# A change to a kernel

A Trainium2 kernel in raw Bass. Each change is traced through the code before it is run; then its result is given, and at the end why.

## The inputs

From the reference program:

~~~python
kernel_name = 'mk_conv_seq_d2_conv_nchw384_r4_236d52'
~~~

The reference program's inputs, by name, type and shape:

~~~text
x: float32 [32, 96, 16, 16]
L0_conv_qkv_w: float32 [96, 288]
L0_conv_qkv_b: float32 [288]
L0_conv_proj_w: float32 [96, 96]
L0_conv_proj_b: float32 [96]
L0_conv_rel_bias: float32 [225, 12]
L0_conv_norm1_g: float32 [96]
L0_conv_norm1_b: float32 [96]
L0_conv_norm2_g: float32 [96]
L0_conv_norm2_b: float32 [96]
L0_conv_fc1_w: float32 [96, 384]
L0_conv_fc1_b: float32 [384]
L0_conv_fc2_w: float32 [384, 96]
L0_conv_fc2_b: float32 [96]
L1_conv_ln_g: float32 [96, 16, 16]
L1_conv_ln_b: float32 [96, 16, 16]
L1_conv_wq_p: float32 [8, 12, 12]
L1_conv_bq_p: float32 [8, 12]
L1_conv_wq_d: float32 [96, 1, 3, 3]
L1_conv_bq_d: float32 [96]
L1_conv_wk_p: float32 [8, 12, 12]
L1_conv_bk_p: float32 [8, 12]
L1_conv_wk_d: float32 [96, 1, 3, 3]
L1_conv_bk_d: float32 [96]
L1_conv_wv_p: float32 [8, 12, 12]
L1_conv_bv_p: float32 [8, 12]
L1_conv_wv_d: float32 [96, 1, 3, 3]
L1_conv_bv_d: float32 [96]
L1_conv_alpha: float32 [8]
L1_conv_w_f: float32 [96, 96]
L1_conv_b_f: float32 [96]
~~~

## The kernel

This version passes the check below. Parts that the changes do not touch are left out, as marked.

~~~python
from contextlib import ExitStack
import numpy as np
import concourse.bass as bass
from concourse import mybir
ALU = mybir.AluOpType
ACT = mybir.ActivationFunctionType
AX_X = mybir.AxisListType.X
F32 = mybir.dt.float32
B, C, H, W = 32, 96, 16, 16
N = H * W
HEADS, HD = 12, 8
WS, SS = 8, 4
WN = WS * WS
GROUP = 4
NG = HEADS // GROUP
PAIRS = 2
HP = HEADS // 2
BANK_HP = 512 // 128
SC = HEADS * WN
VC = HD + 1
HID = 4 * C
HT = HID // 128
REL = 2 * WS - 1
NH2, HC = 8, 12
HALF_C = C // 2
TILE_HEADS = 4
ROUNDS = NH2 // TILE_HEADS
EPS = 1e-5
SCALE = HD ** -0.5
PADW = W + 2
SIDE = 3
TAPS = SIDE * SIDE
# ... lines 33 to 38 stand in the diff
BLOCKED = -1e30
def need(engine, semaphore, count):
    if isinstance(count, int) and count <= 0:
        return
    engine.wait_ge(semaphore, count)
def led_image_loop(engine, step, tail=1, between=None):
    step(-2, -1, 0)
    if between:
        between()
    step(-1, -1, 1)
    image_loop(engine, step, tail)
def image_loop(engine, step, tail=1, lead=1, between=None, start=0):
    for half in range(lead):
        for par in range(2):
            if half * 2 + par >= start:
                step(half * 2 + par, half, par)
        if between:
            between(half)
    with engine.Fori(lead, B // 2 - tail) as i:
        step(i * 2, i, 0)
        step(i * 2 + 1, i, 1)
    for half in range(B // 2 - tail, B // 2):
        step(half * 2, half, 0)
        step(half * 2 + 1, half, 1)
def real(t):
    return not isinstance(t, int) or 0 <= t < B
# ... lines 65 to 68 left out
def is_image(t, other):
    return isinstance(t, int) and t == other
def build(nc, a):
    ctx = ExitStack()
    with ctx:
        def sb(name, shape, dt=F32):
            return ctx.enter_context(nc.sbuf_tensor(name, shape, dt))
        def sem(name):
            return ctx.enter_context(nc.semaphore(name))
        stream = sb("stream", [C, B * N])
        ident = sb("ident", [128, 128])
        center = sb("center", [C, C])
        average = sb("average", [C, C])
        w = {name: sb(name, shape) for name, shape in (
            ("fc1", [C, HID]), ("fc2", [128, HT, C]), ("fc1_b", [128, HT]), ("fc2_b", [C, 1]),
# ... lines 84 to 87 left out
        weights_in = sem("weights_in")
        zeroed_final = sem("zeroed_final")
        with ExitStack() as p1:
            window_attention(nc, p1, a, sem, stream, ident, center, average, w, weights_in, zeroed_final)
        mixed = sb("mixed", [C, B * N])
        stats = sb("stats", [C, B, 6])
        with ExitStack() as p2:
            mlp(nc, p2, sem, stream, mixed, stats, center, average, w)
        with ExitStack() as p3:
# ... lines 97 to 104 stand in the diff
    loads = [
        (w["fc1"][:, :], a["L0_conv_fc1_w"]),
        (w["fc2"][:, :, :], a["L0_conv_fc2_w"].rearrange("(k p) c -> p k c", p=128)),
        (w["fc2_b"][:, :], column("L0_conv_fc2_b")),
# ... lines 109 to 116 left out
    for k, n in enumerate("qkv"):
# ... lines 118 to 123 left out
    loads += [(w["alpha"][h * HC:(h + 1) * HC, :],
               a["L1_conv_alpha"][h:h + 1].rearrange("(b a) -> b a", a=1).to_broadcast((HC, 1))) for h in range(NH2)]
    return loads
def window_attention(nc, ctx, a, sem, stream, ident, center, average, w_late, weights_in, zeroed_final):
    def sb(name, shape, dt=F32):
        return ctx.enter_context(nc.sbuf_tensor(name, shape, dt))
    def bank(name, count=1):
        return ctx.enter_context(nc.psum_tensor(name, [128, count, 512], F32))
    head_mask = sb("head_mask", [C, GROUP])
    shift_mask = sb("shift_mask", [128, PAIRS, WN])
    rel_rows = sb("rel_rows", [128, WN, HEADS])
    bias = sb("bias", [128, PAIRS, SC])
    w_in = sb("w_in", [C, 3 * C])
    w_qkv = sb("w_qkv", [C, 3 * C])
    w_proj = sb("w_proj", [C, C])
    cols = sb("cols", [C, 6])
    b_q = sb("b_q", [C, 1])
# ... lines 141 to 147 stand in the diff
    rstd = sb("rstd", [C, N])
# ... lines 149 to 155 stand in the diff
    recip = sb("recip", [128, HEADS])
    heads_out = sb("heads_out", [128, C])
    out_t = sb("out_t", [C, 2, N])
    ps_scores = bank("ps_scores", NG)
    ps_probs = bank("ps_probs", 2)
    ps_out = bank("ps_out")
    ps_a = bank("ps_a")
    ps_b = bank("ps_b")
    centred = ps_a[0:C, 0, 0:N]
    ps_var = ps_a[0:C, 0, N:2 * N]
    ps_k = ps_a[0:C, 0, 0:N]
# ... lines 167 to 173 stand in the diff
    second_in = sem("second_in")
    rel_in = sem("rel_in")
# ... lines 176 to 189 stand in the diff
    def _(sp):
        def column(name):
            return a[name].rearrange("(c a) -> c a", a=1)
        normalising = ((center[:, :], a["c_center"]), (average[:, :], a["c_average"]))
        first = ((w_in[:, :], a["L0_conv_qkv_w"]),
                 (cols[:, 0:1], column("L0_conv_norm1_g")), (cols[:, 1:2], column("L0_conv_norm1_b")),
# ... lines 196 to 222 stand in the diff
        for upper in range(2):
            for y in range(WS):
                runs = bass.AP(table.tensor, y * REL * HEADS, [[HEADS, WS], [REL * HEADS, WS], [1, WS * HEADS]])
# ... lines 226 to 232 stand in the diff
        nc.gpsimd.memset(w_late["final"][:, :], 0.0).then_inc(zeroed_final, 1)
        nc.gpsimd.memset(v_blocks[:, :, :, :, :, :, :], 0.0).then_inc(zeroed, 1)
        nc.gpsimd.memset(eps[:, :], EPS).then_inc(zeroed, 1)
        pool.wait_ge(zeroed, 2)
        for e in range(2):
            for par in range(2):
                nc.gpsimd.memset(v_blocks[64 * e:64 * e + 64, par, :, :, :, e, HD:VC], 1.0).then_inc(zeroed, 1)
        def subtract_peak(t, p):
            u = t * 2 + p
            pool.wait_ge(s["peak_ready"], u + 1)
            sc = scores[:, p, :].rearrange("p (h m) -> p h m", m=WN)
            nc.gpsimd.tensor_tensor(sc, sc, peak[:, p, :].unsqueeze(2).to_broadcast((128, HEADS, WN)),
                                    ALU.subtract).then_inc(s["shifted"], 1)
        def step(t, half, par):
            subtract_peak(t, 0)
            subtract_peak(t, 1)
        image_loop(pool, step)
    @block.scalar
    def _(act):
        def square(t):
            act.wait_ge(s["centred_ready"], t + 1)
            need(act, s["var_ready"], t)
            nc.scalar.activation(squares[:, :], centred, ACT.Square).then_inc(s["squares_ready"], 1)
        def inverse_deviation(t):
            act.wait_ge(s["var_ready"], t + 1)
# ... lines 258 to 264 stand in the diff
                act.wait_ge(set_up, 5)
            act.wait_ge(s["q_ready"], t + 1)
            need(act, s["scores_ready"], t * 2)
            nc.scalar.activation(q_sb[:, :], ps_q, ACT.Identity, bias=b_q[:, 0:1], scale=SCALE).then_inc(s["q_copied"], 1)
# ... lines 269 to 278 stand in the diff
            nc.scalar.activation(scores[:, p, :], scores[:, p, :], ACT.Exp).then_inc(s["probs_ready"], 1)
        def copy_turned(t, p):
            u = t * 2 + p
            for b, cols_b in enumerate((slice(0, 512), slice(512, SC))):
                act.wait_ge(s["turned"], u * 2 + b + 1)
                need(act, s["pv_ready"], u)
                nc.scalar.copy(probs_t[:, cols_b], ps_probs[:, b, 0:cols_b.stop - cols_b.start]).then_inc(s["turned_copied"], 1)
# ... lines 286 to 292 stand in the diff
            if real(t):
                copy_ot(t, 0, par)
            if real(t + 2):
                square(t + 2)
            if real(t):
                copy_turned(t, 1)
            if real(t + 2):
                inverse_deviation(t + 2)
            if real(t + 1):
                exponent(t + 1, 0)
            if real(t + 2):
                copy_q(t + 2)
            if real(t):
                copy_ot(t, 1, par)
            if real(t + 1):
                copy_turned(t + 1, 0)
            if real(t + 2):
                copy_v(t + 2, par)
            if real(t + 1):
                exponent(t + 1, 1)
        led_image_loop(act, step)
    @block.vector
    def _(dve):
        def set_up_rest():
            dve.wait_ge(second_in, 16 * SECOND)
            dve.wait_ge(pe_set, 4)
            nc.vector.tensor_tensor(b_proj[:, :], ps_out[0:C, 0, 0:1], cols[:, 5:6], ALU.add).then_inc(set_up, 1)
            dve.wait_ge(rel_in, 16 * 2 * WS)
            for p in range(PAIRS):
                nc.vector.tensor_tensor(bias[:, p, :].rearrange("p (h m) -> p h m", m=WN),
                                        rel_rows[:, ::-1, :].rearrange("p m h -> p h m"),
# ... lines 324 to 340 stand in the diff
            nc.vector.scalar_tensor_tensor(out=k_blocks[:, :, :], in0=ps_k.unsqueeze(1).to_broadcast((C, GROUP, N)),
                                           scalar=b_k[:, 0:1],
                                           in1=head_mask[:, :].unsqueeze(2).to_broadcast((C, GROUP, N)),
                                           op0=ALU.add, op1=ALU.mult).then_inc(s["k_copied"], 1)
        def add_bias(t, p):
# ... lines 346 to 348 left out
            nc.vector.tensor_tensor(scores[:, p, :].rearrange("p (g c) -> p g c", g=NG),
                                    ps_scores[:, :, 0:GROUP * WN],
                                    bias[:, p, :].rearrange("p (g c) -> p g c", g=NG), ALU.add).then_inc(s["biased"], 1)
            dve.wait_ge(s["biased"], u + 1)
            need(dve, s["shifted"], u - 1)
            nc.vector.tensor_reduce(peak[:, p, :], scores[:, p, :].rearrange("p (h m) -> p h m", m=WN),
                                    AX_X, ALU.max).then_inc(s["peak_ready"], 1)
# ... lines 356 to 373 stand in the diff
            nc.vector.scalar_tensor_tensor(out=dst, in0=ps_proj, scalar=b_proj[:, 0:1], in1=dst,
                                           op0=ALU.add, op1=ALU.add).then_inc(s["residual_done"], 1)
        def step(t, half, par):
            if real(t + 1):
# ... lines 378 to 385 stand in the diff
                weigh_heads(t, 1)
            if real(t + 1):
                add_bias(t + 1, 1)
            if real(t + 2):
# ... lines 390 to 396 stand in the diff
        nc.vector.tensor_tensor(b_q[:, :], ps_out[0:C, 0, 0:1], cols[:, 2:3], ALU.add).then_inc(set_up, 1)
        nc.vector.tensor_tensor(b_k[:, :], ps_out[0:C, 0, 1:2], cols[:, 3:4], ALU.add).then_inc(set_up, 1)
        nc.vector.tensor_tensor(b_v[:, :], ps_out[0:C, 0, 2:3], cols[:, 4:5], ALU.add).then_inc(set_up, 1)
        dve.wait_ge(set_up, 3)
        nc.vector.tensor_scalar(b_q[:, :], b_q[:, :], SCALE, None, ALU.mult).then_inc(set_up, 1)
        led_image_loop(dve, step, tail=2, between=set_up_rest)
        add_residual(B - 1)
    @block.tensor
    def _(pe):
        def fold_q_k_v():
            pe.wait_ge(consts_in, 16 * FIRST)
            for k in range(3):
                nc.tensor.matmul(ps_out[0:C, 0, k:k + 1], w_in[:, k * C:(k + 1) * C], cols[:, 1:2],
                                 start=True, stop=True, skip_group_check=True).then_inc(pe_set, 1)
        def fold_v():
            pe.wait_ge(second_in, 16 * SECOND)
            pe.wait_ge(set_up, 4)
# ... lines 414 to 420 stand in the diff
        def spread(t):
            pe.wait_ge(s["squares_ready"], t + 1)
            nc.tensor.matmul(ps_var, average[:, :], squares[:, :], start=True, stop=True).then_inc(s["var_ready"], 1)
# ... lines 424 to 438 stand in the diff
                                      start=True, stop=True, skip_group_check=True)
            mm.then_inc(s["v_ready"], 1)
        def score(t, p):
            u = t * 2 + p
# ... lines 443 to 445 left out
            for g in range(NG):
                ch = slice(32 * g, 32 * g + 32)
                for w in range(2):
                    tokens = slice((2 * p + w) * WN, (2 * p + w + 1) * WN)
                    q, k = q_sb[ch, tokens], k_blocks[ch, :, tokens]
                    mm = nc.tensor.matmul(ps_scores[64 * w:64 * w + 64, g, 0:GROUP * WN], q, k, start=True, stop=True)
            mm.then_inc(s["scores_ready"], 1)
        def turn(t, p, between=None):
            u = t * 2 + p
            pe.wait_ge(s["probs_ready"], u + 1)
            for b in range(2):
                need(pe, s["turned_copied"], u * 2)
                if b == 1 and between:
                    between()
                if b == 1:
                    pe.wait_ge(s["q_copied"], up_to(t + 1))
                for q in range(b * BANK_HP, min(HP, (b + 1) * BANK_HP)):
                    mm = nc.tensor.transpose(ps_probs[:, b, (q - b * BANK_HP) * 128:(q - b * BANK_HP + 1) * 128],
                                             scores[:, p, q * 128:(q + 1) * 128], ident[:, :])
                mm.then_inc(s["turned"], 1)
        def weigh(t, p, par):
            u = t * 2 + p
            pe.wait_ge(s["v_copied"], (t + 1) * 4)
            need(pe, s["ot_copied"], u)
# ... lines 470 to 482 stand in the diff
            pe.wait_ge(s["v_copied"], up_to(t + 2) * 4)
            nc.tensor.matmul(ps_proj, w_proj[:, :], out_t[:, par, :], start=True, stop=True).then_inc(s["proj_ready"], 1)
        def step(t, half, par):
            if real(t):
                turn_heads(t, 0)
            if real(t + 2):
                centre(t + 2)
            if is_image(t, -2):
                fold_q_k_v()
            if real(t):
                turn(t, 1)
            if real(t + 2):
                spread(t + 2)
            if real(t):
                weigh(t, 1, par)
            if real(t + 1):
                score(t + 1, 1)
            if real(t + 2):
                make_q(t + 2)
            if real(t):
                turn_heads(t, 1)
            if real(t + 1):
                turn(t + 1, 0, between=(lambda: make_k(t + 2)) if real(t + 2) else None)
            elif real(t + 2):
                make_k(t + 2)
            if real(t + 2):
                make_v(t + 2)
            if real(t + 1):
                weigh(t + 1, 0, 1 - par)
            if real(t):
                project(t, par)
            if real(t + 2):
                score(t + 2, 0)
        pe.wait_ge(normalising_in, 16 * 2)
        led_image_loop(pe, step, between=fold_v)
def chunk_loop(engine, n, step):
    step(0, 0, 0)
    step(1, 0, 1)
    with engine.Fori(1, n // 2 - 1) as i:
        step(i * 2, i, 0)
        step(i * 2 + 1, i, 1)
    step(n - 2, n // 2 - 1, 0)
# ... lines 525 to 531 stand in the diff
    fc1_b = sb("fc1_b_folded", [128, HT])
    squares = sb("squares2", [C, 2, CHUNK])
# ... lines 534 to 540 stand in the diff
    ps_centred = ps_y[0:C, :, :]
    ps_var = ps_hidden[:, 2 * HT - 2:2 * HT, :]
    eps_set = sem("eps_set")
    set_up = sem("set_up_mlp")
# ... lines 545 to 551 stand in the diff
        nc.gpsimd.memset(eps[:, :], EPS).then_inc(eps_set, 1)
    @block.tensor
    def _(pe):
        def centre(k, par):
            need(pe, s["centred_copied"], k - 1)
            nc.tensor.matmul(ps_centred[:, par, :], center[:, :], stream[:, bass.ds(k * CHUNK, CHUNK)],
                             start=True, stop=True).then_inc(s["centred_ready"], 1)
        def spread(k, par):
            pe.wait_ge(s["squares_ready"], k + 1)
            need(pe, s["log_ready"], k - 1)
            nc.tensor.matmul(ps_var[0:C, par, :], average[:, :], squares[:, par, :],
                             start=True, stop=True).then_inc(s["var_ready"], 1)
        def normalise_step(k, half, par):
            if not is_image(k, CHUNKS - 1):
# ... lines 566 to 568 left out
        for h in range(HT):
            nc.tensor.matmul(ps_var[:, 1, h:h + 1], w["fc1"][:, h * 128:(h + 1) * 128], w["norm2_b"][:, :],
                             start=True, stop=True, skip_group_check=True).then_inc(pe_set, 1)
        pe.wait_ge(set_up, 2)
        chunk_loop(pe, CHUNKS, normalise_step)
        def up(k, par):
            need(pe, s["gelu_ready"], (k - 1) * HT)
            for h in range(HT):
# ... lines 577 to 583 stand in the diff
                                      start=(h == 0), stop=(h == HT - 1))
            mm.then_inc(s["y_ready"], 1)
        def step(k, half, par):
            if not is_image(k, CHUNKS - 1):
                up(k + 1, 1 - par)
            down(k, par)
        pe.wait_ge(s["normed_ready"], 1)
        up(0, 0)
        pe.wait_ge(s["normed_ready"], CHUNKS)
        chunk_loop(pe, CHUNKS, step)
    @block.scalar
    def _(act):
        def square(k, par):
            act.wait_ge(s["centred_ready"], k + 1)
            need(act, s["var_ready"], k - 1)
            nc.scalar.activation(squares[:, par, :], ps_centred[:, par, :], ACT.Square).then_inc(s["squares_ready"], 1)
        def normalise_step(k, half, par):
            if not is_image(k, CHUNKS - 1):
                square(k + 1, 1 - par)
            act.wait_ge(s["var_ready"], k + 1)
            need(act, s["rstd_ready"], k - 1)
            nc.scalar.activation(log_var[:, par, :], ps_var[0:C, par, :], ACT.Ln, bias=eps[:, 0:1]).then_inc(s["log_ready"], 1)
            act.wait_ge(s["log_ready"], k + 1)
            need(act, s["normed_ready"], k - 1)
            nc.scalar.activation(rstd[:, par, :], log_var[:, par, :], ACT.Exp, scale=-0.5).then_inc(s["rstd_ready"], 1)
# ... lines 609 to 612 left out
        def step(k, half, par):
            need(act, s["y_ready"], k - 1)
            for h in range(HT):
                act.wait_ge(s["hidden_ready"], k * HT + h + 1)
                nc.scalar.activation(hidden[:, par, h, :], ps_hidden[:, par * HT + h, :], ACT.Gelu,
                                     bias=fc1_b[:, h:h + 1]).then_inc(s["gelu_ready"], 1)
# ... lines 619 to 621 left out
    def _(dve):
        nc.vector.tensor_scalar(fc1[:, :], w["fc1"][:, :], w["norm2_g"][:, 0:1], None, ALU.mult).then_inc(set_up, 1)
        dve.wait_ge(pe_set, HT)
        nc.vector.tensor_tensor(fc1_b[:, :], ps_var[:, 1, 0:HT], w["fc1_b"][:, :], ALU.add).then_inc(set_up, 1)
        def copy_centred(k, par):
            dve.wait_ge(s["squares_ready"], k + 1)
            nc.vector.tensor_copy(mixed[:, bass.ds(k * CHUNK, CHUNK)], ps_centred[:, par, :]).then_inc(s["centred_copied"], 1)
        def normalise_step(k, half, par):
            if not is_image(k, CHUNKS - 1):
                copy_centred(k + 1, 1 - par)
            dve.wait_ge(s["rstd_ready"], k + 1)
            dve.wait_ge(s["centred_copied"], k + 1)
            chunk = mixed[:, bass.ds(k * CHUNK, CHUNK)]
            nc.vector.tensor_tensor(chunk, chunk, rstd[:, par, :], ALU.mult).then_inc(s["normed_ready"], 1)
        copy_centred(0, 0)
# ... lines 637 to 659 stand in the diff
AHEAD = 6
def lap_loop(engine, step):
    for t in range(SLOTS):
        step(t, 0, t)
    with engine.Fori(1, B // SLOTS - 2) as i:
        for slot in range(SLOTS):
            step(i * SLOTS + slot, i, slot)
    for t in range(B - 2 * SLOTS, B):
        step(t, t // SLOTS, t % SLOTS)
def channel_attention(nc, ctx, sem, stream, mixed, stats, ident, average, w, stack_ones, out):
    def sb(name, shape, dt=F32):
        return ctx.enter_context(nc.sbuf_tensor(name, shape, dt))
    def bank(name, count=1):
        return ctx.enter_context(nc.psum_tensor(name, [128, count, 512], F32))
    moments = sb("moments", [C, B, 2])
    mean2 = sb("mean2", [C, B, 2])
    mean = sb("mean", [C, B])
# ... lines 677 to 701 left out
    ps_qk, ps_v = ps_qk_banks[:, :, 0:N], ps_v_banks[:, :, 0:N]
# ... lines 703 to 707 left out
    ps_y = ps_y_bank[0:C, 0, 0:N]
# ... lines 709 to 712 left out
    zeroed = sem("zeroed3")
    ones_in = sem("ones_in")
    moments_set = sem("moments_set")
    moments_pe = sem("moments_pe")
    log_set = sem("log_set")
    rstd_set = sem("rstd_set")
    products_set = sem("products_set")
    weights_turned = sem("weights_turned")
    weights_copied = sem("weights_copied")
    alpha_set = sem("alpha_set")
    taps_scaled = sem("taps_scaled")
    products_zeroed = sem("products_zeroed")
    written = [sem(f"written{k}") for k in range(SLOTS)]
    stacked_sp = [sem(f"stacked_sp{k}") for k in range(SLOTS)]
    stacked_pool = [sem(f"stacked_pool{k}") for k in range(SLOTS)]
    out_done = [sem("out_done0"), sem("out_done1")]
    s = {n: sem(n + "_3") for n in (
# ... lines 730 to 736 left out
    def gather(engine, t, lap, slot, half, landed):
# ... lines 738 to 740 left out
        for i in range(SIDE):
            rows = bass.AP(image.tensor, image.offset + half * TILE_HEADS * HC * PADW * PADW + i * PADW,
                           [[PADW * PADW, HC], [HC * PADW * PADW, TILE_HEADS], [1, ROWS]])
            engine.dma_start(x_stack[64 * half + i * HC:64 * half + (i + 1) * HC, slot, :, :], rows).then_inc(landed[slot], 16)
    block = ctx.enter_context(nc.Block())
    @block.sync
    def _(sp):
        for half in range(ROUNDS):
            sp.dma_start(x_stack[64 * half + SIDE * HC:64 * half + STACK, :, :, :].rearrange("p b h m -> p (b h) m"),
                         stack_ones[:, 0, 0:1, :].to_broadcast((SIDE + 1, SLOTS * TILE_HEADS, ROWS))).then_inc(ones_in, 16)
        pads_zeroed(sp)
        def write(t, slot):
            sp.wait_ge(s["x_padded"], t + 1)
            sp.dma_start(padded_x[bass.ds(t, 1)].rearrange("a p m -> (a p) m"), x_pad[:, slot, :, :].rearrange("p r c -> p (r c)")).then_inc(written[slot], 16)
        def store(t, par):
            sp.wait_ge(s["y_ready"], t + 1)
            sp.dma_start(out[bass.ds(t, 1)].rearrange("a c h w -> c (a h w)"), y_sb[:, par, :]).then_inc(out_done[par], 16)
# ... lines 758 to 761 left out
        def step(t, lap, slot):
            if not past(t + SLOTS):
                gather(sp, t + SLOTS, lap + 1, slot, 0, stacked_sp)
            if not is_image(t, 0):
                store(t - 1, 1 - slot % 2)
            if not past(t + AHEAD):
                write(t + AHEAD, (slot + AHEAD) % SLOTS)
        lap_loop(sp, step)
        store(B - 1, 1)
        for par in range(2):
            sp.wait_ge(out_done[par], 16 * (B // 2))
# ... lines 773 to 785 left out
        def step(t, lap, slot):
            if not past(t + SLOTS):
                gather(pool, t + SLOTS, lap + 1, slot, 1, stacked_pool)
        lap_loop(pool, step)
    @block.scalar
    def _(act):
# ... lines 792 to 799 left out
        def take_moment(t, par):
            need(act, s["normed"], t - 1)
            nc.scalar.copy(moment[:, par, :], moments[:, bass.ds(t, 1), :].rearrange("p a b -> p (a b)")).then_inc(s["moment_ready"], 1)
        def pad_x(t, lap, slot):
            act.wait_ge(s["normed"], t + 1)
            need(act, written[slot], lap * 16)
            nc.scalar.copy(x_pad[:, slot, 1:H + 1, 1:W + 1], grid(mixed[:, bass.ds(t * N, N)])).then_inc(s["x_padded"], 1)
        def copy_qk(t):
            act.wait_ge(s["qk_ready"], t + 1)
            need(act, s["tok_ready"], t)
            nc.scalar.copy(qk_sb[:, :, :], ps_qk).then_inc(s["qk_copied"], 1)
        def copy_v(t, par):
            act.wait_ge(s["v_ready"], t + 1)
            need(act, s["av_ready"], t - 1)
            nc.scalar.copy(v_sb[:, par, :, :], ps_v).then_inc(s["v_copied"], 1)
        def exponent(t):
            act.wait_ge(s["shifted"], t + 1)
            nc.scalar.activation(logits[:, :, :], logits[:, :, :], ACT.Exp).then_inc(s["exp_ready"], 1)
        def copy_av(t):
            act.wait_ge(s["av_ready"], t + 1)
            need(act, s["final_ready"], t)
            nc.scalar.copy(av_sb[:, :], ps_av).then_inc(s["av_copied"], 1)
# ... lines 822 to 825 left out
        for place, kind in enumerate((1, 0, 2)):
            act.wait_ge(weights_turned, SIDE * (kind + 1))
            for half in range(ROUNDS):
                rows, heads = slice(64 * half, 64 * half + STACK), slice(half * HALF_C, (half + 1) * HALF_C)
                columns = slice(place * HC, (place + 1) * HC) if kind < 2 else slice(0, HC)
                nc.scalar.copy(conv_w[rows, kind // 2, :, :, columns],
                               ps_weights[kind][rows, :, heads].rearrange("p j (h c) -> p j h c", c=HC)).then_inc(weights_copied, 1)
        act.wait_ge(weights_turned, 3 * SIDE + 1)
        nc.scalar.copy(final_w[:, :], ps_final).then_inc(weights_copied, 1)
# ... lines 835 to 840 left out
        def step(t, lap, slot):
            if not is_image(t, 0):
                copy_av(t - 1)
            if not past(t + 1):
                copy_qk(t + 1)
            exponent(t)
            if not past(t + AHEAD + 1):
                take_moment(t + AHEAD + 1, (slot + AHEAD + 1) % 2)
            if not past(t + 1):
                copy_v(t + 1, 1 - slot % 2)
            if not past(t + AHEAD):
                pad_x(t + AHEAD, lap + (slot + AHEAD) // SLOTS, (slot + AHEAD) % SLOTS)
# ... lines 853 to 855 left out
    def _(dve):
# ... lines 857 to 860 left out
        nc.vector.tensor_tensor(mean[:, :], mean2[:, :, 0], mean2[:, :, 1], ALU.add).then_inc(moments_set, 1)
        dve.wait_ge(moments_set, 2)
        nc.vector.tensor_scalar(mean[:, :], mean[:, :], 0.5, None, ALU.mult).then_inc(moments_set, 1)
# ... lines 864 to 867 left out
        nc.vector.tensor_tensor(spread2[:, :, :], mean2[:, :, :], mean2[:, :, :], ALU.mult).then_inc(moments_set, 1)
        dve.wait_ge(moments_set, 5)
        nc.vector.scalar_tensor_tensor(out=spread2[:, :, :], in0=deviations, scalar=2.0 / N, in1=spread2[:, :, :],
                                       op0=ALU.mult, op1=ALU.add).then_inc(moments_set, 1)
        dve.wait_ge(moments_pe, 2)
        nc.vector.tensor_reduce(spread2[:, :, 0], ps_moments.rearrange("p (t e) -> p t e", e=2), AX_X,
                                ALU.add).then_inc(moments_set, 1)
        nc.vector.tensor_scalar(moments[:, :, 1], mean[:, :], -1.0, None, ALU.mult).then_inc(moments_set, 1)
        def take_gain(t, par):
            dve.wait_ge(s["moment_ready"], t + 1)
            need(dve, s["normed"], t)
            nc.vector.scalar_tensor_tensor(out=x_gained[:, :], in0=mixed[:, bass.ds(t * N, N)], scalar=moment[:, par, 1:2],
                                           in1=w["ln_g"][:, :], op0=ALU.add, op1=ALU.mult).then_inc(s["gained"], 1)
        def take_offset(t, par):
            dve.wait_ge(s["gained"], t + 1)
            nc.vector.scalar_tensor_tensor(out=mixed[:, bass.ds(t * N, N)], in0=x_gained[:, :], scalar=moment[:, par, 0:1],
                                           in1=w["ln_b"][:, :], op0=ALU.mult, op1=ALU.add).then_inc(s["normed"], 1)
# ... lines 885 to 888 left out
        def shift_logits(t):
# ... lines 890 to 893 left out
            nc.vector.tensor_tensor(logits[:, :, :], ps_gram, peak[:, :].unsqueeze(2).to_broadcast((128, ROUNDS, HC)),
                                    ALU.subtract).then_inc(s["shifted"], 1)
        def normalise(t):
            dve.wait_ge(s["exp_ready"], t + 1)
            nc.vector.tensor_reduce(row_sum[:, :], logits[:, :, :], AX_X, ALU.add).then_inc(s["sum_ready"], 1)
            dve.wait_ge(s["sum_ready"], t + 1)
            nc.vector.reciprocal(recip_sum[:, :], row_sum[:, :]).then_inc(s["recip_ready"], 1)
            dve.wait_ge(s["recip_ready"], t + 1)
            need(dve, s["av_ready"], t)
            for r in range(ROUNDS):
                nc.vector.scalar_tensor_tensor(
# ... lines 905 to 907 left out
                    op0=ALU.mult, op1=ALU.mult).then_inc(s["attn_ready"], 1)
        def finish(t, half, par):
            dve.wait_ge(s["final_ready"], t + 1)
            need(dve, out_done[par], half * 16)
            nc.vector.scalar_tensor_tensor(out=y_sb[:, par, :], in0=ps_y, scalar=w["final_b"][:, 0:1],
                                           in1=mixed[:, bass.ds(t * N, N)], op0=ALU.add, op1=ALU.add).then_inc(s["y_ready"], 1)
        take_gain(0, 0)
        take_offset(0, 0)
        nc.vector.reciprocal(recip_alpha[:, :], w["alpha"][:, :]).then_inc(alpha_set, 1)
# ... lines 917 to 921 left out
        for k in range(3):
            taps = w["taps"][:, k, :].rearrange("p (i j) -> p j i", i=SIDE)
            for half in range(ROUNDS):
                at = 64 * half
# ... lines 926 to 938 left out
        def step(t, lap, slot):
            copy_tokens(t)
            if not past(t + AHEAD):
                take_gain(t + AHEAD, (slot + AHEAD) % 2)
            shift_logits(t)
            if not past(t + AHEAD):
                take_offset(t + AHEAD, (slot + AHEAD) % 2)
            normalise(t)
            if not is_image(t, 0):
                finish(t - 1, lap * 2 + (slot // 2 if slot % 2 else slot // 2 - 1), 1 - slot % 2)
# ... lines 949 to 951 left out
    def _(pe):
# ... lines 953 to 963 left out
        def convolve(t, slot, kind, ps, ready):
            for j in range(SIDE):
                for r in range(ROUNDS):
                    rows = slice(64 * r, 64 * r + STACK)
                    for k in range(TILE_HEADS):
                        mm = nc.tensor.matmul(ps[32 * k:32 * k + 32, r, :], conv_w[rows, kind, j, k, :],
# ... lines 970 to 976 left out
        def turn_tokens(t):
            pe.wait_ge(s["qk_copied"], t + 1)
            need(pe, s["tok_copied"], t)
            for n in range(2):
                for r in range(ROUNDS):
                    mm = nc.tensor.transpose(ps_tok[:, n, r, :], qk_sb[:, r, n * 128:(n + 1) * 128], ident[:, :])
            mm.then_inc(s["tok_ready"], 1)
        def gram(t):
            pe.wait_ge(s["tok_copied"], t + 1)
            need(pe, s["shifted"], t)
            for r in range(ROUNDS):
                for n in range(2):
                    for k in range(TILE_HEADS):
                        mm = nc.tensor.matmul(ps_gram[32 * k:32 * k + 32, r, :], tokens[:, n, r, 32 * k:32 * k + 32],
                                              tokens[:, n, r, 32 * k + HC:32 * k + 2 * HC], start=(n == 0), stop=(n == 1))
            mm.then_inc(s["gram_ready"], 1)
        def attend(t, par):
# ... lines 994 to 996 left out
            for r in range(ROUNDS):
                mm = nc.tensor.matmul(ps_av[64 * r:64 * r + 64, :], attn[:, r, :], v_sb[:, par, r, :], start=True, stop=True)
# ... lines 999 to 1006 left out
        def step(t, lap, slot):
            turn_tokens(t)
            if not past(t + 1):
                await_taps(t + 1, lap + (slot + 1) // SLOTS, (slot + 1) % SLOTS)
            if not is_image(t, 0):
                attend(t - 1, 1 - slot % 2)
            if not past(t + 1):
                convolve(t + 1, (slot + 1) % SLOTS, 0, ps_qk, s["qk_ready"])
                pe.wait_ge(s["v_copied"], t + 1)
            gram(t)
            if not past(t + 1):
                convolve(t + 1, (slot + 1) % SLOTS, 1, ps_v, s["v_ready"])
            if not is_image(t, 0):
                finalise(t - 1)
# ... lines 1021 to 1066 left out
~~~

## The check

Each version is built for the chip and then run in the instruction-level simulator with its race detector on. The run must end, and the outputs must be finite and agree with the reference within bounds. A version can fail by a data race, a semaphore race, a deadlock, NaN or inf, wrong values, a read of memory that it has not written, or a refusal by the build. The simulator fills memory that was never written with NaN and refuses most reads of bytes that still belong to an earlier tile. The race detector takes semaphore waits and drains, with what follows from them, as order. Queue order serves between TensorE's matmuls and transposes, except in the row-tile case below; on another engine it does not order a compute instruction's write after an earlier compute instruction's read, whatever the distance. It also counts as data races, when nothing orders them, two engines on one PSUM bank and 32-partition quadrant, reads included; two matmuls from different row tiles of one tiling mode into one bank and quadrant; and two Pool instructions in which different Q7 cores both read or both write the same 16 partitions, the cores being counted from each operand's start partition. A wait on an engine's compute instruction covers its earlier compute instructions. Most reads of SBUF or PSUM bytes last written under another tensor's name are refused, padding included.

## Change 1, to the kernel above

~~~diff
--- before.py
+++ after.py
@@ -33,6 +33,8 @@
 STACK = SIDE * HC + SIDE + 1
 PATCH = (H - 1) * PADW + W
 CHUNK = 2 * N
+LOADS = ((0, 1), (1, 1), (2, 1), (3, 1), (4, B - 4))
+UNROLLED = 3
 ROWS = H * PADW
 SET_HEADS = 3
 SETS = -(-NH2 // SET_HEADS)
@@ -97,8 +99,14 @@
             channel_attention(nc, p3, sem, stream, mixed, stats, ident, average, w, a["c_stack_ones"], a["out"])
 def grid(ap, width=W):
     return ap.rearrange("p (r c) -> p r c", c=width)
-def windows(ap):
-    return ap.rearrange("p (a w r c) -> p a w r c", a=2, w=2, r=WS)
+def shifted(ap, p):
+    rows = grid(ap)
+    if p == 0:
+        return rows[:, :, SS:SS + WS]
+    wrapped = rows[:, :, WS + SS:W]
+    return bass.AP(wrapped.tensor, wrapped.offset, [*wrapped.ap[:-1], [-(WS + SS), 2], [1, SS]])
+def window_rows(ap, p):
+    return ap.rearrange("p (r c) -> p r c", c=WS) if p == 0 else ap.rearrange("p (r b c) -> p r b c", b=2, c=SS)
 def weight_loads(a, w):
     def column(name, k=0, n=C):
         return a[name][k * n:(k + 1) * n].rearrange("(c a) -> c a", a=1)
@@ -141,7 +149,6 @@
     b_k = sb("b_k", [C, 1])
     b_v = sb("b_v", [C, 1])
     b_proj = sb("b_proj", [C, 1])
-    x_in = sb("x_in", [C, 2, N])
     squares = sb("squares", [C, N])
     log_var = sb("log_var", [C, N])
     eps = sb("eps", [C, 1])
@@ -149,7 +156,7 @@
     normed = sb("normed", [C, N])
     q_sb = sb("q_sb", [C, N])
     k_blocks = sb("k_blocks", [C, GROUP, N])
-    v_blocks = sb("v_blocks", [128, 2, PAIRS, HP + 2, 2, 2, VC])
+    v_blocks = sb("v_blocks", [128, 2, PAIRS, 2, HP + 2, 2, VC])
     scores = sb("scores", [128, PAIRS, SC])
     peak = sb("peak", [128, PAIRS, HEADS])
     probs_t = sb("probs_t", [128, SC])
@@ -167,7 +174,7 @@
     ps_q = ps_probs[0:C, 1, 512 - N:512]
     ps_v = ps_b[:, 0, 0:PAIRS * C].rearrange("p (w c) -> p w c", c=C)
     ps_proj = ps_b[0:C, 0, 0:N]
-    ps_pv = ps_out[:, 0, 0:HP * 4 * VC].rearrange("p (q w e c) -> p q w e c", q=HP, w=2, e=2)
+    ps_pv = ps_out[:, 0, 0:HEADS * VC].rearrange("p (h c) -> p h c", c=VC)
     ps_ot = ps_out[0:C, 0, 384:512]
     normalising_in = sem("normalising_in")
     consts_in = sem("consts_in")
@@ -176,14 +183,13 @@
     set_up = sem("set_up")
     pe_set = sem("pe_set")
     zeroed = sem("zeroed")
-    x_landed = [sem("x_landed0"), sem("x_landed1")]
+    x_landed = [sem(f"x_landed{k}") for k in range(len(LOADS))]
     s = {n: sem(n) for n in (
-        "rolled", "centred_ready", "squares_ready", "var_ready", "log_ready", "rstd_ready", "normed_ready",
+        "centred_ready", "squares_ready", "var_ready", "log_ready", "rstd_ready", "normed_ready",
         "q_ready", "k_ready", "q_copied", "k_copied", "v_ready", "v_copied",
         "scores_ready", "biased", "peak_ready", "shifted", "probs_ready", "turned", "turned_copied",
         "pv_ready", "recip_ready", "heads_ready", "ot_ready", "ot_copied", "proj_ready", "residual_done")}
-    FIRST, SECOND = 7, 4
-    LEAD = 4
+    FIRST, SECOND = 7, 7
     x = a["x"]
     block = ctx.enter_context(nc.Block())
     @block.sync
@@ -196,27 +202,23 @@
                  *((cols[:, 2 + k:3 + k], a["L0_conv_qkv_b"][k * C:(k + 1) * C].rearrange("(c a) -> c a", a=1))
                    for k in range(3)),
                  (head_mask[:, :], a["c_head_mask"]))
-        second = ((shift_mask[:, :, :], a["c_shift_mask"]), (ident[:, :], a["c_ident"]),
+        second = (*((shift_mask[WN * top:WN * (top + 1), left, :], a["c_shift_mask"][WN * left:WN * (left + 1), top])
+                    for top in range(2) for left in range(2)), (ident[:, :], a["c_ident"]),
                   (w_proj[:, :], a["L0_conv_proj_w"]), (cols[:, 5:6], column("L0_conv_proj_b")))
         assert (len(first), len(second)) == (FIRST, SECOND)
         late = weight_loads(a, w_late)
-        def step(t, half, par):
-            need(sp, s["rolled"], (t - 1) * 3)
-            xt = x[bass.ds(t, 1)] if not isinstance(t, int) else x[t:t + 1]
-            xt = xt.rearrange("a c h w -> c (a h w)")
-            sp.dma_start(x_in[:, par, 0:N - SS * W], xt[:, SS * W:N]).then_inc(x_landed[par], 16)
-            sp.dma_start(x_in[:, par, N - SS * W:N], xt[:, 0:SS * W]).then_inc(x_landed[par], 16)
-        def after_pair(half):
-            if half == 1:
-                sp.wait_ge(zeroed_final, 1)
-            for dst, src in late[half - 1::LEAD - 1] if half else ():
-                sp.dma_start(dst, src).then_inc(weights_in, 16)
-        step(0, 0, 0)
+        def load(k):
+            t, count = LOADS[k]
+            images = x[t:t + count].rearrange("b c h w -> c b (h w)")
+            rows = stream[:, t * N:(t + count) * N].rearrange("p (b n) -> p b n", n=N)
+            sp.dma_start(rows[:, :, 0:N - SS * W], images[:, :, SS * W:N]).then_inc(x_landed[k], 16)
+            sp.dma_start(rows[:, :, N - SS * W:N], images[:, :, 0:SS * W]).then_inc(x_landed[k], 16)
+        load(0)
         for dst, src in normalising:
             sp.dma_start(dst, src).then_inc(normalising_in, 16)
         for dst, src in first:
             sp.dma_start(dst, src).then_inc(consts_in, 16)
-        step(1, 0, 1)
+        load(1)
         for dst, src in second:
             sp.dma_start(dst, src).then_inc(second_in, 16)
         table = a["L0_conv_rel_bias"]
@@ -226,7 +228,11 @@
                 at = upper * WN + y * WS
                 sp.dma_start(rel_rows[at:at + WS, :, :].rearrange("p (r c) h -> p r (c h)", r=WS),
                              runs).then_inc(rel_in, 16)
-        image_loop(sp, step, lead=LEAD, between=after_pair, start=2)
+        for k in range(2, len(LOADS)):
+            load(k)
+        sp.wait_ge(zeroed_final, 1)
+        for dst, src in late:
+            sp.dma_start(dst, src).then_inc(weights_in, 16)
         sp.wait_ge(weights_in, 16 * len(late))
     @block.gpsimd
     def _(pool):
@@ -258,7 +264,7 @@
             need(act, s["rstd_ready"], t)
             nc.scalar.activation(log_var[:, :], ps_var, ACT.Ln, bias=eps[:, 0:1]).then_inc(s["log_ready"], 1)
             act.wait_ge(s["log_ready"], t + 1)
-            need(act, s["normed_ready"], t)
+            need(act, s["normed_ready"], t * PAIRS)
             nc.scalar.activation(rstd[:, :], log_var[:, :], ACT.Exp, scale=-0.5).then_inc(s["rstd_ready"], 1)
         def copy_q(t):
             if is_image(t, 0):
@@ -269,10 +275,10 @@
         def copy_v(t, par):
             act.wait_ge(s["v_ready"], t + 1)
             need(act, s["pv_ready"], (t - 1) * 2)
-            for w in range(2):
+            for top in range(2):
                 for e in range(2):
-                    src = ps_v[64 * w:64 * w + 64].rearrange("p a (q e d) -> p a q e d", q=HP, e=2)
-                    nc.scalar.copy(v_blocks[64 * e:64 * e + 64, par, :, 0:HP, w, e, 0:HD],
+                    src = ps_v[64 * top:64 * top + 64].rearrange("p w (q e d) -> p w q e d", q=HP, e=2)
+                    nc.scalar.copy(v_blocks[64 * e:64 * e + 64, par, :, top, 0:HP, e, 0:HD],
                                    src[:, :, :, e, :]).then_inc(s["v_copied"], 1)
         def exponent(t, p):
             act.wait_ge(s["shifted"], t * 2 + p + 1)
@@ -286,7 +292,7 @@
         def copy_ot(t, p, par):
             act.wait_ge(s["ot_ready"], t * 2 + p + 1)
             need(act, s["proj_ready"], t - 1)
-            nc.scalar.copy(out_t[:, par, p * 2 * WN:(p + 1) * 2 * WN], ps_ot).then_inc(s["ot_copied"], 1)
+            nc.scalar.copy(shifted(out_t[:, par, :], p), window_rows(ps_ot, p)).then_inc(s["ot_copied"], 1)
         nc.scalar.preload_act_table_set("natural_log_exp_and_others")
         act.wait_ge(zeroed, 6)
         def step(t, half, par):
@@ -324,17 +330,12 @@
                                         shift_mask[:, p, :].unsqueeze(1).to_broadcast((128, HEADS, WN)),
                                         ALU.add).then_inc(set_up, 1)
             dve.wait_ge(set_up, 8)
-        def roll(t, half, par):
-            dve.wait_ge(x_landed[par], (half + 1) * 32)
-            src = grid(x_in[:, par, :])
-            dst = windows(stream[:, bass.ds(t * N, N)])
-            for w, c0, n, at in ((0, 0, WS, SS), (1, 0, SS, WS + SS), (1, SS, SS, 0)):
-                nc.vector.tensor_copy(dst[:, :, w, :, c0:c0 + n],
-                                      src[:, :, at:at + n].rearrange("p (a r) c -> p a r c", a=2)).then_inc(s["rolled"], 1)
         def normalise(t):
             dve.wait_ge(s["rstd_ready"], t + 1)
             need(dve, s["v_ready"], t)
-            nc.vector.tensor_tensor(normed[:, :], centred, rstd[:, :], ALU.mult).then_inc(s["normed_ready"], 1)
+            for p in range(PAIRS):
+                nc.vector.tensor_tensor(window_rows(normed[:, p * 2 * WN:(p + 1) * 2 * WN], p), shifted(centred, p),
+                                        shifted(rstd[:, :], p), ALU.mult).then_inc(s["normed_ready"], 1)
         def copy_k(t):
             dve.wait_ge(s["k_ready"], t + 1)
             need(dve, s["scores_ready"], t * 2)
@@ -356,18 +357,12 @@
         def weigh_heads(t, p):
             u = t * 2 + p
             dve.wait_ge(s["pv_ready"], u + 1)
-            need(dve, s["heads_ready"], u * 2)
-            for w in range(2):
-                rows = slice(64 * w, 64 * w + 64)
-                nc.vector.reciprocal(recip[rows, :].rearrange("p (q e) -> p q e", e=2),
-                                     ps_pv[rows, :, w, :, HD]).then_inc(s["recip_ready"], 1)
-            dve.wait_ge(s["recip_ready"], (u + 1) * 2)
+            need(dve, s["heads_ready"], u)
+            nc.vector.reciprocal(recip[:, :], ps_pv[:, :, HD]).then_inc(s["recip_ready"], 1)
+            dve.wait_ge(s["recip_ready"], u + 1)
             need(dve, s["ot_ready"], u)
-            for w in range(2):
-                rows = slice(64 * w, 64 * w + 64)
-                r = recip[rows, :].rearrange("p (q e) -> p q e", e=2).unsqueeze(3).to_broadcast((64, HP, 2, HD))
-                nc.vector.tensor_tensor(heads_out[rows, :].rearrange("p (q e d) -> p q e d", q=HP, e=2),
-                                        ps_pv[rows, :, w, :, 0:HD], r, ALU.mult).then_inc(s["heads_ready"], 1)
+            nc.vector.tensor_tensor(heads_out[:, :].rearrange("p (h d) -> p h d", d=HD), ps_pv[:, :, 0:HD],
+                                    recip[:, :].unsqueeze(2).to_broadcast((128, HEADS, HD)), ALU.mult).then_inc(s["heads_ready"], 1)
         def add_residual(t):
             dve.wait_ge(s["proj_ready"], t + 1)
             dst = stream[:, bass.ds(t * N, N)]
@@ -378,8 +373,6 @@
                 add_bias(t + 1, 0)
             if real(t - 1):
                 add_residual(t - 1)
-            if real(t + 3):
-                roll(t + 3, half + 1 + par, 1 - par)
             if real(t + 2):
                 normalise(t + 2)
             if real(t):
@@ -390,7 +383,6 @@
                 copy_k(t + 2)
             if real(t + 1):
                 weigh_heads(t + 1, 0)
-        roll(0, 0, 0)
         dve.wait_ge(consts_in, 16 * FIRST)
         nc.vector.tensor_scalar(w_qkv[:, :], w_in[:, :], cols[:, 0:1], None, ALU.mult).then_inc(set_up, 1)
         dve.wait_ge(pe_set, 3)
@@ -414,7 +406,9 @@
             nc.tensor.matmul(ps_out[0:C, 0, 0:1], w_proj[:, :], b_v[:, 0:1], start=True, stop=True).then_inc(pe_set, 1)
             pe.wait_ge(set_up, 6)
         def centre(t):
-            pe.wait_ge(s["rolled"], (t + 1) * 3)
+            for k, (first, count) in enumerate(LOADS):
+                if is_image(t, min(first, UNROLLED)):
+                    pe.wait_ge(x_landed[k], 32)
             need(pe, s["k_copied"], t)
             nc.tensor.matmul(centred, center[:, :], stream[:, bass.ds(t * N, N)],
                              start=True, stop=True).then_inc(s["centred_ready"], 1)
@@ -424,15 +418,15 @@
         def make_q(t):
             if is_image(t, 0):
                 pe.wait_ge(set_up, 1)
-            pe.wait_ge(s["normed_ready"], t + 1)
+            pe.wait_ge(s["normed_ready"], (t + 1) * PAIRS)
             need(pe, s["turned_copied"], (t - 1) * 4)
             nc.tensor.matmul(ps_q, w_qkv[:, 0:C], normed[:, :], start=True, stop=True,
                              skip_group_check=True).then_inc(s["q_ready"], 1)
         def make_k(t):
-            pe.wait_ge(s["normed_ready"], t + 1)
+            pe.wait_ge(s["normed_ready"], (t + 1) * PAIRS)
             nc.tensor.matmul(ps_k, w_qkv[:, C:2 * C], normed[:, :], start=True, stop=True).then_inc(s["k_ready"], 1)
         def make_v(t):
-            pe.wait_ge(s["normed_ready"], t + 1)
+            pe.wait_ge(s["normed_ready"], (t + 1) * PAIRS)
             need(pe, s["residual_done"], t - 2)
             for p in range(PAIRS):
                 mm = nc.tensor.matmul(ps_v[:, p, :], normed[:, p * 2 * WN:(p + 1) * 2 * WN], w_qkv[:, 2 * C:3 * C],
@@ -470,13 +464,15 @@
             for q in range(HP):
                 if q % BANK_HP == 0:
                     pe.wait_ge(s["turned_copied"], u * 2 + q // BANK_HP + 1)
-                mm = nc.tensor.matmul(ps_out[:, 0, q * 4 * VC:(q + 3) * 4 * VC], probs_t[:, q * 128:(q + 1) * 128],
-                                      v_blocks[:, par, p, q:q + 3, :, :, :].rearrange("p q w e c -> p (q w e c)"),
-                                      start=True, stop=True, skip_group_check=True)
+                for top in range(2):
+                    mm = nc.tensor.matmul(ps_out[64 * top:64 * top + 64, 0, q * 2 * VC:(q + 3) * 2 * VC],
+                                          probs_t[:, q * 128 + 64 * top:q * 128 + 64 * top + 64],
+                                          v_blocks[:, par, p, top, q:q + 3, :, :].rearrange("p q e c -> p (q e c)"),
+                                          start=True, stop=True, skip_group_check=True)
             mm.then_inc(s["pv_ready"], 1)
         def turn_heads(t, p):
             u = t * 2 + p
-            pe.wait_ge(s["heads_ready"], (u + 1) * 2)
+            pe.wait_ge(s["heads_ready"], u + 1)
             nc.tensor.transpose(ps_ot, heads_out[:, :], ident[:, :]).then_inc(s["ot_ready"], 1)
         def project(t, par):
             pe.wait_ge(s["ot_copied"], (t + 1) * 2)
@@ -525,7 +521,7 @@
     step(n - 1, n // 2 - 1, 1)
 def mlp(nc, ctx, sem, stream, mixed, stats, center, average, w):
     CHUNKS = B * N // CHUNK
-    QUARTERS = 4
+    HALVES = 2
     def sb(name, shape, dt=F32):
         return ctx.enter_context(nc.sbuf_tensor(name, shape, dt))
     fc1 = sb("fc1_scaled", [C, HID])
@@ -534,7 +530,6 @@
     log_var = sb("log_var2", [C, 2, CHUNK])
     rstd = sb("rstd2", [C, 2, CHUNK])
     eps = sb("eps2", [C, 1])
-    summed = sb("summed", [C, 2, CHUNK])
     hidden = sb("hidden", [128, 2, HT, CHUNK])
     ps_hidden = ctx.enter_context(nc.psum_tensor("ps_hidden", [128, 2 * HT, CHUNK], F32))
     ps_y = ctx.enter_context(nc.psum_tensor("ps_y", [128, 2, CHUNK], F32))
@@ -545,7 +540,7 @@
     pe_set = sem("pe_set_mlp")
     s = {n: sem(n + "_2") for n in (
         "centred_ready", "squares_ready", "centred_copied", "var_ready", "log_ready", "rstd_ready", "normed_ready",
-        "hidden_ready", "gelu_ready", "y_ready", "sum_ready", "mixed_ready", "stats_ready")}
+        "hidden_ready", "gelu_ready", "y_ready", "mixed_ready", "stats_ready")}
     block = ctx.enter_context(nc.Block())
     @block.gpsimd
     def _(pool):
@@ -577,7 +572,7 @@
                 nc.tensor.matmul(ps_hidden[:, par * HT + h, :], fc1[:, h * 128:(h + 1) * 128],
                                  mixed[:, bass.ds(k * CHUNK, CHUNK)], start=True, stop=True).then_inc(s["hidden_ready"], 1)
         def down(k, par):
-            need(pe, s["sum_ready"], k - 1)
+            need(pe, s["mixed_ready"], (k - 1) * HALVES)
             for h in range(HT):
                 pe.wait_ge(s["gelu_ready"], k * HT + h + 1)
                 mm = nc.tensor.matmul(ps_y[0:C, par, :], w["fc2"][:, h, :], hidden[:, par, h, :],
@@ -637,23 +632,14 @@
         chunk_loop(dve, CHUNKS, normalise_step)
         def step(k, half, par):
             dve.wait_ge(s["y_ready"], k + 1)
-            need(dve, s["mixed_ready"], (k - 1) * 2 * QUARTERS)
-            nc.vector.scalar_tensor_tensor(out=summed[:, par, :], in0=ps_y[0:C, par, :], scalar=w["fc2_b"][:, 0:1],
-                                           in1=stream[:, bass.ds(k * CHUNK, CHUNK)],
-                                           op0=ALU.add, op1=ALU.add).then_inc(s["sum_ready"], 1)
-            dve.wait_ge(s["sum_ready"], k + 1)
+            def images(ap):
+                return ap.rearrange("p (j n) -> p j n", n=N)
+            y, x, to = images(ps_y[0:C, par, :]), images(stream[:, bass.ds(k * CHUNK, CHUNK)]), images(mixed[:, bass.ds(k * CHUNK, CHUNK)])
+            for here, there in ((slice(0, N - SS * W), slice(SS * W, N)), (slice(N - SS * W, N), slice(0, SS * W))):
+                nc.vector.scalar_tensor_tensor(out=to[:, :, there], in0=y[:, :, here], scalar=w["fc2_b"][:, 0:1],
+                                               in1=x[:, :, here], op0=ALU.add, op1=ALU.add).then_inc(s["mixed_ready"], 1)
+            dve.wait_ge(s["mixed_ready"], (k + 1) * HALVES)
             for j in range(2):
-                src = windows(summed[:, par, j * N:(j + 1) * N])
-                dst = mixed[:, bass.ds(k * CHUNK + j * N, N)].rearrange("p (a r b c) -> p a r b c", a=4, r=SS, b=4)
-                blocks, order = (slice(1, 4, 2), slice(0, 3, 2)), (slice(None), slice(None, None, -1))
-                for top in range(2):
-                    for left in range(2):
-                        rows, cs = slice(top * SS, top * SS + SS), slice(left * SS, left * SS + SS)
-                        nc.vector.tensor_copy(
-                            dst[:, blocks[top], :, blocks[left], :].rearrange("p a r b c -> p a b r c"),
-                            src[:, order[top], order[left], rows, cs]).then_inc(s["mixed_ready"], 1)
-            for j in range(2):
-                dve.wait_ge(s["mixed_ready"], k * 2 * QUARTERS + (j + 1) * QUARTERS)
                 nc.vector.bn_stats(stats[:, bass.ds(k * 2 + j, 1), :], mixed[:, bass.ds(k * CHUNK + j * N, N)]).then_inc(s["stats_ready"], 1)
         chunk_loop(dve, CHUNKS, step)
 SLOTS = 4
~~~

### Trace

1. Hunks in the diff's order:
   - `LOADS` and `UNROLLED` are new; `shifted` and `window_rows` replace `windows`.
   - `x_in` is gone, `v_blocks` is reordered to `[128, 2, PAIRS, 2, HP + 2, 2, VC]`, and `ps_pv` shrinks to 108 columns.
   - `x_landed` becomes five semaphores, `rolled` goes, and `SECOND` is 7.
   - SP loads images straight into `stream` and loads `shift_mask` in four pieces; the late weights come in one run.
   - ACT: `normed_ready` is counted in twos, `copy_v` is reindexed, and `copy_ot` scatters.
   - DVE: `roll` is removed, `normalise` gathers twice, and `weigh_heads` is one pair of instructions.
   - PE: `centre` waits on `x_landed`, and `weigh` issues two half-width matmuls per q.
   - MLP: `summed`, `sum_ready` and `QUARTERS` go; two row pieces are written to `mixed`.

2. Token geometry. The DMA puts image elements 64..255 at `stream` 0..191 and 0..63 at 192..255, so stream row r is image row (r+4)%16 with columns unshifted. `shifted(ap, 0)` takes columns 4..11. `shifted(ap, 1)` starts at 12 with `[-(WS + SS), 2], [1, SS]`, giving 12..15 and then 0..3. These are the two column windows of an image rolled by 4. All offsets stay in 0..255 of the row, and dim 0 is still the partition step. Pair p is now the column window, and the 128 tokens are 16 rows by 8, so the first 64 are the top window.

3. Does the mask follow? The old layout had partition 64·left+n and pair = top. The new load puts `c_shift_mask[WN*left..., top]` at `shift_mask[WN*top..., left, :]`, which is the needed exchange. There are four pieces plus `ident`, `w_proj` and one column, so 7 = `SECOND`. `bias` is built after `second_in` reaches 112. `rel_rows` is equal on both halves, so it needs no exchange.

4. Is `stream` landed before each read? `centre(t)` with int t waits for load k where t equals `min(first, 3)`: t=0,1,2 take loads 0,1,2, and t=3 takes loads 3 and 4. `led_image_loop` calls steps -2, -1, 0 and 1 with int t, so `centre(0..3)` all have int arguments. The loop begins at t=2 with `centre(4)`, after load 4 (images 4..31) has fully landed. Each semaphore has exactly two DMAs, and 32 is their full total, as the Trainium skill on DMA asks of completion counts. In `window_attention` the DVE reads `stream` only in `add_residual(t)`, after `proj_ready`, which follows PE's wait. SP needs nothing from the compute chain before its loads; `zeroed_final` comes from Pool's first memset. No cycle appears there.

5. The removed roll also took DVE waits with it. The `x_in` reuse wait goes with `x_in`. The overwrite of `stream[t]` by the residual comes after `centre(t)`, through the chain to `proj_ready`. Nothing else leaned on `rolled`.

6. `normalise(t)`: shapes are (96,16,8) for p=0 and (96,16,2,4) for p=1. Is a `tensor_tensor` with three free dims legal? The old `weigh_heads` used q, e, d with strides 36, 9, 1 from PSUM, which do not merge, and that built. There is one PSUM input and one SBUF input. Reversed steps were already used in `rel_rows[:, ::-1, :]`. Two increments per image: `make_q`, `make_k` and `make_v` wait for (t+1)·2, i.e. 2, 4, ..., 64. `rstd` is rewritten after t·2. `make_k` overwrites `centred` in `ps_a` only after both gathers. The write of `normed` is held by `v_ready` t. Counts agree throughout.

7. `v_blocks`: `ps_v[64*top.., w, (q e d)]` goes to `v_blocks[64*e.., par, :, top, 0:HP, e, 0:HD]`; both sides are (64,2,6,8). There are still four `v_copied` increments. The zero memset covers everything, and the ones memset still indexes e in the sixth place, strides 288, 144 and 18. The size is unchanged: 1152 floats.

8. `weigh`: `probs_t` column q·128+64·top+n holds that window's queries, and its rows are (e, m). The rhs is 3·2·9 = 54 columns. At q=0 columns 0..53 are written, at q=1 18..71, and at q=5 90..143; `q:q+3` ends at 8 = HP+2. The surplus in columns of q+1 and q+2 is overwritten by the next `start=True` matmul. The last surplus, 108..143, stays below `ps_ot` at 384. Could clearing bits hurt? The Trainium skill on PSUM says `first_mm` clears bits of the bank and quadrants, not data, and no accumulation is open here. Outputs start at partitions 0 and 64 with K=128, so these are column tiles rather than different row tiles; no collision of that kind. The increment sits on the last matmul issued.

9. `weigh_heads`: `ps_pv` column h·9+8 is the sum, with h=2q+e. `recip_ready` u+1, `heads_ready` u and u+1 are each one per u, and `turn_heads` waits u+1. At u=0 the needs are skipped; at u=63 the recip wait is 64. Rewriting `ps_out` in `weigh(u)` needs `ot_copied` u, which implies the previous `heads_ready`; the DVE read of that bank is therefore over.

10. `copy_ot` writes `shifted(out_t[:, par, :], p)`, restoring natural columns, which is the order of `stream` for the residual. `p` and `par` are Python ints, so the offsets are static. Might the interleaved p=0 and p=1 writes be unordered? `copy_ot(t,1)` waits for `ot_ready`, which follows `weigh(t,1)`, which needs `copy_ot(t,0)`. Together the two calls cover all 256 columns; `project` waits for both. Slot reuse keeps `proj_ready` t-1.

11. MLP step: here 0..191 goes to 64..255 and here 192..255 to 0..63, the inverse row roll; columns are already natural. The source is PSUM and `stream`, so no operand overlaps the output. Can `mixed[k]` be overwritten before `up(k)` read it? `y_ready` k+1 comes after all GELUs of chunk k, hence after all its up matmuls. `bn_stats` waits (k+1)·2. `down(k)` reuses its `ps_y` bank after (k-1)·2, covering chunk k-2: k=2 needs 2, k=15 needs 28. No printed reader of `sum_ready` is left.

12. Names and space: `windows`, `LEAD` and `QUARTERS` have no printed use left; the omitted lines cannot be inspected. SBUF shrinks by `x_in` and `summed`. Semaphores change by a few.

13. No fault was found. The riskiest new access is the hand-built wrapped pattern of `shifted(…, 1)`, closed by `[-(WS + SS), 2], [1, SS]` from offset 12 staying inside each row; next is the single landing of load 4, closed by `is_image(t, min(first, UNROLLED))` at t=3. What remains open is a builder objection to that pattern, or something in omitted lines. The forecast is a pass.

Verdict before the run: it passes the check (chance of passing: 88 in 100).

### Result

The version passed the check. It also gave the right result on a Trainium2 chip.

## Why change 1 passed

A near version failed with a data race:

~~~text
RaceCondition: Single-core race (core 0)
READ(stream) without proper synchronization with prior op WRITE(stream) that updates x_landed4 to 16, but this READ only waited on x_landed4 >= 0. The prior op is SDMA packets on HWDGE queue of SP (qSPDynamicHW) engines 0,1,2,3,4,5,6,7,8,9,10,11,12,13,14,15 (#40 on engine 0).
Prior Instruction I-92 :  SP DMACopy out=[dt.float32@stream_set+1024:[[8192, 96], [256, 28], [1, 192]]] in=[dt.float32@in_x_set+98368:[[256, 96], [24576, 28], [1, 192]]] queue=qSPDynamicHW mode=Copy oob_is_err=True cce_op=AluOpType.bypass single_packet=False ant_dge_precooked=True  update:S[x_landed4]+=16
[cut]
~~~

From that version to this one:

~~~diff
--- before.py
+++ after.py
@@ -35,4 +35,5 @@
 CHUNK = 2 * N
 LOADS = ((0, 1), (1, 1), (2, 1), (3, 1), (4, B - 4))
+UNROLLED = 3
 ROWS = H * PADW
 SET_HEADS = 3
@@ -407,5 +408,5 @@
         def centre(t):
             for k, (first, count) in enumerate(LOADS):
-                if is_image(t, first):
+                if is_image(t, min(first, UNROLLED)):
                     pe.wait_ge(x_landed[k], 32)
             need(pe, s["k_copied"], t)
~~~

The weak spot is the last load, `(4, B - 4)`: 28 images on `x_landed[4]`. `led_image_loop` and `image_loop` call PE's `step` with Python ints for t = -2, -1, 0, 1, so `centre(t + 2)` sees ints 0 to 3. Image 4 onward is centred inside `Fori`, where t is a register value, and `is_image` returns False for anything that is not an int. `if is_image(t, min(first, UNROLLED)):` moves load 4's wait to t = 3, the last int call, where `pe.wait_ge(x_landed[k], 32)` covers both of its DMAs before image 4 is read.

The near version had `if is_image(t, first):`. With first = 4 that is never true, so no wait on `x_landed4` was emitted. Its message fits: the READ "only waited on x_landed4 >= 0". The prior write I-92 starts at `stream_set+1024`, which is 4 × 256, and takes 28 images of 192 elements: the first DMA of `load(4)`. The message is cut before the reader; it is likely the `centre` matmul.

The deciding rule comes from the code: `is_image` needs an int. That a DMA's data has landed only at the full count is the Trainium skill's page on DMA. What the near version would do on a chip: not run.

The trace in hindsight. The forecast was right. Step 4 decided it: load 4 is waited for at t=3, and "The loop begins at t=2 with `centre(4)`" holds on recount, since the int calls give `centre(0..3)` and both DMAs sum to 32. The recounts agree: 108 columns in `ps_pv`, 1152 floats in `v_blocks`, strides 288, 144 and 18, last `weigh` columns 90..143, and 28 for `down` at k=15. Step 13 put the wrapped pattern first and load 4 second; the near version's race shows that load 4 was the live risk. The result settles the doubt over a builder objection to that pattern. Step 12 rested on left-out lines for unused names.

To carry over. When loads are merged so that one semaphore wait covers images read in a runtime loop, check that the wait's Python-side condition is met on an unrolled trip before that loop; a test needing an int never fires inside a `Fori` where t is a register value.
